# Feed-forward stage reordered: up projection run during the median search and masked afterwards, with new phase order, buffer counts and a PSUM scratch for the search

A Trainium2 kernel in Tile, reviewed for correctness before it was run.

## The reference

~~~python
import numpy as np
import jax
import jax.numpy as jnp
def _softmax(x, axis=-1):
    return jax.nn.softmax(x, axis=axis)
def _gelu(x):
    return jax.nn.gelu(x, approximate=True)
def _silu(x):
    return jax.nn.silu(x)
def _sigmoid(x):
    return jax.nn.sigmoid(x)
def _layernorm(x, axis=-1, eps=1e-05):
    m = jnp.mean(x, axis=axis, keepdims=True)
    v = jnp.var(x, axis=axis, keepdims=True)
    return (x - m) / jnp.sqrt(v + eps)
def _scatter_add(tgt, idx, src, axis=0):
    return tgt.at[idx].add(src)
def _segment_sum(src, seg, n):
    return jax.ops.segment_sum(src, seg, n)
kernel_name = 'mk_perceiver_d1_seqx_r4_887c45'
def setup_inputs(seed: int=0):
    np.random.seed(seed)
    _w = jnp.asarray
    def _rec_inputs():
        import jax
        import jax.numpy as jnp
        _rk = jax.random.key(seed)
        x = -0.0003929 + 0.9999 * jax.random.normal(jax.random.fold_in(_rk, 1), (16, 64, 1024), jnp.float32)
        _lenS = 64 - jax.random.randint(jax.random.fold_in(_rk, 7), (16,), 0, max(1, 64 // 4) + 1, jnp.int32)
        _lenS2 = 1601 - jax.random.randint(jax.random.fold_in(_rk, 8), (16,), 0, max(1, 1601 // 4) + 1, jnp.int32)
        _ctx_1024P = jax.random.normal(jax.random.fold_in(_rk, 11), (16, 16, 256), jnp.float32)
        _ctx_1024c = jax.random.dirichlet(jax.random.fold_in(_rk, 511), 0.3 * jnp.ones((16,), jnp.float32), (16, 1601))
        _ctx_1024t = jnp.einsum('bsk,bkd->bsd', _ctx_1024c, _ctx_1024P)
        _ctx_1024t = _ctx_1024t * jax.lax.rsqrt(jnp.mean(jnp.square(_ctx_1024t)) + 1e-12) * 0.953939
        ctx_1024 = -1.39393e-06 + 0.999914 * (_ctx_1024t + 0.3 * jax.random.normal(jax.random.fold_in(_rk, 611), (16, 1601, 256), jnp.float32))
        _validS = jnp.arange(64)[None, :] < _lenS[:, None]
        _validS2 = jnp.arange(1601)[None, :] < _lenS2[:, None]
        _causal = jnp.tril(jnp.ones((64, 64), dtype=bool))
        mask_SxS2_ff0 = jnp.where(jnp.ones((64, 1601), dtype=bool), 0.0, -1000000000.0).astype(jnp.float32)
        return (x, ctx_1024, mask_SxS2_ff0)
    x, ctx_1024, mask_SxS2_ff0 = _rec_inputs()
    def _L0_xattn_setup():
        import math
        import jax, jax.numpy as jnp
        import numpy as np
        N_HEADS = 32
        N_KV_HEADS = 8
        N_REP = N_HEADS // N_KV_HEADS
        HEAD_DIM = 1024 // N_HEADS
        key = jax.random.key(seed)
        kq, kk, kv = jax.random.split(key, 3)
        B, S, T = (2, 512, 512)
        q = jax.random.normal(kq, (B, S, N_HEADS * HEAD_DIM), dtype=jnp.float32)
        k = jax.random.normal(kk, (B, T, N_KV_HEADS * HEAD_DIM), dtype=jnp.float32)
        v = jax.random.normal(kv, (B, T, N_KV_HEADS * HEAD_DIM), dtype=jnp.float32)
        mask = jnp.zeros((S, T), dtype=jnp.float32)
        return {'q': q, 'k': k, 'v': v, 'start_pos': 0, 'mask': mask}
    _L0_xattn_all = _L0_xattn_setup()
    _L0_xattn_in = {k: v for k, v in _L0_xattn_all.items() if k in ()}
    del _L0_xattn_all
    def _L0_attn_setup():
        import jax, jax.numpy as jnp
        import numpy as np
        K_FACTOR = 0.5
        key = jax.random.key(seed)
        k1, k2, k3, k4 = jax.random.split(key, 4)
        B, S, H, I = (1, 512, 1024, 2752)
        x = jax.random.normal(k1, (B, S, H), dtype=jnp.float32)
        w_gate = jax.random.normal(k2, (I, H), dtype=jnp.float32) * 0.02
        w_up = jax.random.normal(k3, (I, H), dtype=jnp.float32) * 0.02
        w_down = jax.random.normal(k4, (H, I), dtype=jnp.float32) * 0.02
        return {'x': x, 'w_gate': w_gate, 'w_up': w_up, 'w_down': w_down}
    _L0_attn_all = _L0_attn_setup()
    _L0_attn_in = {k: v for k, v in _L0_attn_all.items() if k in ('w_gate', 'w_up', 'w_down')}
    del _L0_attn_all
    def _L0_ffn_setup():
        import jax, jax.numpy as jnp
        import numpy as np
        B_, S, D = (4, 1024, 1024)
        E, R, O = (8, 16, 1024)
        TOP_K = 2
        SCALING = 8.0 / R
        key = jax.random.key(seed)
        ks = jax.random.split(key, 5)
        x = jax.random.normal(ks[0], (B_, S, D), dtype=jnp.float32)
        router_w = jax.random.normal(ks[1], (E, D), dtype=jnp.float32) * (1.0 / np.sqrt(D))
        router_b = jax.random.normal(ks[2], (E,), dtype=jnp.float32) * 0.01
        A = jax.random.normal(ks[3], (E, R, D), dtype=jnp.float32) * (1.0 / np.sqrt(D))
        Bm = jax.random.normal(ks[4], (E, O, R), dtype=jnp.float32) * 0.02
        return {'x': x, 'router_w': router_w, 'router_b': router_b, 'A': A, 'Bm': Bm}
    _L0_ffn_all = _L0_ffn_setup()
    _L0_ffn_in = {k: v for k, v in _L0_ffn_all.items() if k in ('router_w', 'router_b', 'A', 'Bm')}
    del _L0_ffn_all
    return {'x': x, 'ctx_1024': ctx_1024, 'mask_SxS2_ff0': mask_SxS2_ff0, 'L0_attn_w_gate': _L0_attn_in['w_gate'], 'L0_attn_w_up': _L0_attn_in['w_up'], 'L0_attn_w_down': _L0_attn_in['w_down'], 'L0_ffn_router_w': _L0_ffn_in['router_w'], 'L0_ffn_router_b': _L0_ffn_in['router_b'], 'L0_ffn_A': _L0_ffn_in['A'], 'L0_ffn_Bm': _L0_ffn_in['Bm']}
def reference(x, ctx_1024, mask_SxS2_ff0, L0_attn_w_gate, L0_attn_w_up, L0_attn_w_down, L0_ffn_router_w, L0_ffn_router_b, L0_ffn_A, L0_ffn_Bm):
    import jax
    import jax.numpy as jnp
    def _L0_xattn_ref(q, k, v, start_pos, mask):
        import math
        import jax, jax.numpy as jnp
        import numpy as np
        N_HEADS = 32
        N_KV_HEADS = 8
        N_REP = N_HEADS // N_KV_HEADS
        HEAD_DIM = 1024 // N_HEADS
        b, s, _ = q.shape
        t = k.shape[1]
        xq = q.reshape(b, s, N_KV_HEADS, N_REP, HEAD_DIM)
        xk = k.reshape(b, t, N_KV_HEADS, HEAD_DIM)
        xv = v.reshape(b, t, N_KV_HEADS, HEAD_DIM)
        scores = jnp.einsum('bsgrd,btgd->bgrst', xq, xk) / math.sqrt(HEAD_DIM)
        scores = scores + mask
        probs = jax.nn.softmax(scores.astype(jnp.float32), axis=-1).astype(q.dtype)
        out = jnp.einsum('bgrst,btgd->bsgrd', probs, xv)
        return out.reshape(b, s, N_HEADS * HEAD_DIM)
    def _L0_attn_ref(x, w_gate, w_up, w_down):
        import jax, jax.numpy as jnp
        import numpy as np
        K_FACTOR = 0.5
        s = jax.nn.silu(jnp.einsum('bsh,ih->bsi', x, w_gate))
        B, S, I = s.shape
        k = int(K_FACTOR * I)
        _, idx = jax.lax.top_k(-jnp.abs(s), k)
        flat = s.reshape(B * S, I)
        rows = jnp.arange(B * S)[:, None]
        flat = flat.at[rows, idx.reshape(B * S, k)].set(0.0)
        s = flat.reshape(B, S, I)
        s = s * jnp.einsum('bsh,ih->bsi', x, w_up)
        return jnp.einsum('bsi,hi->bsh', s, w_down)
    def _L0_ffn_ref(x, router_w, router_b, A, Bm):
        import jax, jax.numpy as jnp
        import numpy as np
        B_, S, D = (4, 1024, 1024)
        E, R, O = (8, 16, 1024)
        TOP_K = 2
        SCALING = 8.0 / R
        flat = x.reshape(-1, x.shape[-1])
        N = flat.shape[0]
        logits = flat @ router_w.T + router_b
        probs = jax.nn.softmax(logits, axis=-1)
        topv, topi = jax.lax.top_k(probs, TOP_K)
        gates = topv / jnp.sum(topv, axis=-1, keepdims=True)
        w = jnp.zeros((N, E), dtype=flat.dtype).at[jnp.arange(N)[:, None], topi].add(gates)
        h = jnp.einsum('nd,erd->ner', flat, A)
        hw = h * w[:, :, None]
        out = jnp.einsum('ner,eor->no', hw, Bm) * SCALING
        return out.reshape(*x.shape[:-1], O)
    x = x + _L0_xattn_ref(_layernorm(x, axis=-1), ctx_1024, ctx_1024, 0, mask_SxS2_ff0)
    x = x + _L0_attn_ref(_layernorm(x, axis=-1), L0_attn_w_gate, L0_attn_w_up, L0_attn_w_down)
    x = x + _L0_ffn_ref(_layernorm(x, axis=-1), L0_ffn_router_w, L0_ffn_router_b, L0_ffn_A, L0_ffn_Bm)
    return x
_drawn_inputs = setup_inputs
def setup_inputs(seed=0):
    import zlib
    import numpy as np
    out = dict(_drawn_inputs(seed))
    spreads = {'mask_SxS2_ff0': (0.0, 0.8)}
    factors = {'L0_ffn_router_w': 2.84, 'L0_ffn_router_b': 8.0}
    for name, (base, spread) in spreads.items():
        noise = np.random.default_rng([zlib.crc32(name.encode()), seed]).standard_normal(out[name].shape)
        drawn = base * np.exp(spread * noise) if base else spread * noise
        out[name] = jnp.asarray(drawn.astype(out[name].dtype))
    for name, factor in factors.items():
        out[name] = (out[name] * factor).astype(out[name].dtype)
    return out
~~~

## The kernel before

This version passed the check below.

Parts that the change does not touch are left out, as marked.

~~~python
import math
from contextlib import ExitStack
import concourse.bass as bass
import concourse.tile as tile
from concourse import mybir
from concourse.masks import make_identity
from concourse._compat import with_exitstack
F32 = mybir.dt.float32
I32 = mybir.dt.int32
BF16 = mybir.dt.bfloat16
I16 = mybir.dt.int16
U8 = mybir.dt.uint8
AF = mybir.ActivationFunctionType
ALU = mybir.AluOpType
AX = mybir.AxisListType
PSUM = bass.MemoryType.PSUM
P = 128
B, S, D = 16, 64, 1024
T, C = 1601, 256
HD = 32
NT = B * S // P
NTC = (T + P - 1) // P
TL = T - (NTC - 1) * P
PARTS = [(0, 289), (289, 801), (801, 1089), (1089, T)]
NCH = len(PARTS)
I = 2752
IC = 344
NIC = I // IC
NH = D // P
NIB = (I + P - 1) // P
NCC = NIC // 2
NB = NIB // 2
PARTS_D = [(0, 3), (3, 6), (6, 9), (9, NB)]
HC = D // 2
WC = 3 * HC
GW, DW = NCC * (NH // 2) * IC, NB * HC
NU = 16
assert I % 2 == 0
K_ZERO = I // 2
E, R = 8, 16
SCALING = 8.0 / R
EPS = 1e-5
LOWEST = -3.0e38
# ... lines 44 to 58 left out
):
    nc = tc.nc
    const = ctx.enter_context(tc.tile_pool(name="const", bufs=1))
    dram = ctx.enter_context(
        tc.tile_pool(name="dram", bufs=1, space=bass.MemoryType.DRAM)
    )
    small = ctx.enter_context(tc.tile_pool(name="small", bufs=4))
    ident = const.tile([P, P], F32, name="ident")
    make_identity(nc, ident)
    neg_half = const.tile([P, 1], F32, name="neg_half")
# ... lines 69 to 79 left out
    class Norm:
        def __init__(self, xt, name):
            self.xt, self.name = xt, name
            self.st = small.tile([P, 2, 6], F32, tag="st", name=f"st_{name}")
        def half(self, j):
            dve.bn_stats(self.st[:, j, :], self.xt[:, j * 512 : (j + 1) * 512])
        def end(self):
            name = self.name
            mv = small.tile([P, 2], F32, tag="mv", name=f"mv_{name}")
            dve.bn_aggr(mv, self.st)
            ve = small.tile([P, 1], F32, tag="ve", name=f"ve_{name}")
            dve.tensor_scalar(ve, mv[:, 1:2], EPS, None, ALU.add)
            rstd = small.tile([P, 1], F32, tag="rstd", name=f"rstd_{name}")
# ... lines 93 to 95 left out
    def new_pool(stack, name, bufs, side="left", space=bass.MemoryType.SB):
        return stack.enter_context(
            tc.tile_pool(name=name, bufs=bufs, side=side, space=space, reuse_waits="tile")
# ... lines 99 to 111 left out
    ps_s = new_pool(early, "ps_s", 1, "left", PSUM)
    ps_t = new_pool(early, "ps_t", 4, "right", PSUM)
    xs = [dram.tile([P, D], F32, tag=f"xs{i}", name=f"xs{i}") for i in range(NT)]
    ts = [
        dram.tile([4, P, w.shape[2]], F32, tag=f"ts{k}", name=f"ts{k}")
# ... lines 117 to 124 left out
    def sums_in(u):
        (w, _), n = sum_columns(u)
        sums[u] = twp.tile([P, 4, DW // NU], F32, tag="tw", name=f"tw{u}")[:, :, :n]
# ... lines 128 to 137 left out
    def load_x(i, parts=1):
        x[i] = xp.tile([P, D], F32, tag="x", name=f"x{i}")
# ... lines 140 to 142 left out
    mask2 = a1.tile([P, T], F32, name="mask2")
    qT, kv, oT, rs_tok = {}, {}, {}, {}
    def load_kv(b):
        kT = [ktp.tile([P, T], F32, tag="kT", name=f"kT{b}_{h}") for h in range(2)]
        v = [vp.tile([P, NTC, P], F32, tag="v", name=f"v{b}_{h}") for h in range(2)]
        full = (NTC - 1) * P
        for h in range(2):
            rows = ctx_t[b, h * P : (h + 1) * P]
            if b == h == 0:
                for t0, t1 in PARTS:
                    cols = slice(t0, t1)
                    sp_queue.dma_start(kT[h][:, cols], rows[:, cols])
                    for half in range(2):
                        sp_queue.dma_start(
                            mask2[half * S : (half + 1) * S, cols], mask[:, cols]
                        )
            else:
                sp_queue.dma_start(kT[h], rows)
        for h in range(2):
# ... lines 162 to 167 left out
    def scaled_rows(i, norm, engine):
        xn = xnp.tile([P, 2, 4, 4, HD], F32, tag="xn", name=f"xn{i}")
# ... lines 170 to 175 left out
    def turn_queries(i, xn, h):
        if h == 0:
            qT[i] = qtp.tile([P, 2, 2, 4, S], F32, tag="qt", name=f"qt{i}")
        pt = ps_t.tile([P, 4, P], F32, tag="pt", name=f"ptq{i}_{h}")
# ... lines 180 to 186 left out
    class Group:
# ... lines 188 to 191 left out
        def scores(self, c, spare=False):
            b, h, rh = self.b, self.h, self.rh
            if c == 0:
                self.sc = [
                    scp.tile([P, T], F32, tag=f"sc{g}", name=f"sc{g}_{self.name}")
                    for g in range(4)
                ]
                self.mx = small.tile([P, 4, NCH], F32, tag="mx", name=f"mx_{self.name}")
                self.sums = small.tile([P, 4], F32, tag="sums", name=f"sums_{self.name}")
# ... lines 201 to 203 left out
            homes = [[(ps_s, f"ps{g}"), (ps_t, "pt")] for g in range(3)]
            homes.append([(ps_t, "pt"), (ps_o, "po")])
            self.ps = []
            for g in range(4):
                home, tag = homes[g][spare]
                ps = home.tile([P, 512], F32, tag=tag, name=f"ps{g}_{self.name}_{c}")
                self.ps.append(ps)
            for g in range(4):
                rows = slice(g * HD, (g + 1) * HD)
# ... lines 213 to 220 left out
        def masked(self, c, heads=range(4)):
# ... lines 222 to 233 left out
            if c == NCH - 1 and 2 in heads:
                self.nm = small.tile([P, 4], F32, tag="nm", name=f"nm_{self.name}")
# ... lines 236 to 241 left out
        def turn(self, heads):
            copies, rest = [], None
            for g in heads:
                self.pT[g] = ptp.tile([P, NTC, P], F32, tag="pT", name=f"pT{g}_{self.name}")
            parts = [(g, q, q + 4) for g in heads for q in range(0, NTC - 1, 4)]
            for g, c0, c1 in parts + [(g, NTC - 1, NTC) for g in heads]:
# ... lines 248 to 250 left out
                else:
                    pt = ps_t.tile([P, 4, P], F32, tag="pt", name=f"pt{g}_{self.name}_{c0}")
# ... lines 253 to 255 left out
                for c in range(c0, c1):
                    pe.transpose(
                        pt[:w, k + c - c0, :], self.sc[g][:, c * P : c * P + w], ident
                    )
                copies.append(
                    (self.pT[g][:w, c0:c1, :], pt[:w, k : k + c1 - c0, :])
                )
            return copies
        def values(self, c0, c1):
            if c0 == 0:
                self.po = ps_o.tile([P, 512], F32, tag="po", name=f"po_{self.name}")
                self.po = self.po[:, :P]
            po, v = self.po, kv[self.b][1][self.h]
            for c in range(c0, c1):
                w = min(P, T - c * P)
                for g in range(4):
                    pe.matmul(
                        po[g * HD : (g + 1) * HD, :],
                        v[:w, c, g * HD : (g + 1) * HD],
                        self.pT[g][:w, c, :],
# ... lines 276 to 278 left out
        def keep(self):
            i, bb = self.b // 2, self.b % 2
            if bb == 0 and self.h == 0 and self.rh == 0:
                oT[i] = otp.tile([P, 2, 4, 2, S], F32, tag="oT", name=f"oT{i}")
                rs_tok[i] = small.tile([P, 2, 4, 4], F32, tag="rs", name=f"rs{i}")
            act.copy(
                oT[i][:, self.h, 2 * self.rh : 2 * self.rh + 2, bb, :],
                self.po.rearrange("p (r s) -> p r s", r=2),
            )
            for rl in range(2):
# ... lines 289 to 293 left out
    def finish_tile(i, h, home=ps_t, tag="pt"):
        if h == 0:
            att[i] = xnp.tile([P, 2, 4, 4, HD], F32, tag="xn", name=f"att{i}")
        rows = att[i][:, h]
        pt = home.tile([P, 4, P], F32, tag=tag, name=f"pto{i}_{h}")
# ... lines 299 to 319 left out
    warm = ps_t.tile([P, 4, P], F32, tag="pt", name="warm")
# ... lines 321 to 333 left out
    for n in range(ng):
# ... lines 335 to 341 left out
        if n == ng - 3:
            for j in range(2):
                x[j] = xp.tile([P, D], F32, tag="x", name=f"x{j}_f")
                sp_queue.dma_start(x[j], xs[j])
        for d in range(2):
            add = None
            long = (groups[n + 1], 2 * d + 1) if n + 1 < ng and n + d > 0 else None
            short = (groups[n + 1 + d], 2 - 2 * d) if n + 1 + d < ng else None
            if long:
                long[0].scores(long[1])
# ... lines 352 to 356 left out
            copies = group.turn((2 * d, 2 * d + 1))
            on_act = 3 if last else 5
            for copy in copies[:on_act]:
                act.copy(*copy)
# ... lines 361 to 392 left out
            if last:
                xn = first[d].tile([P, D], F32, tag=("xn", "oT")[d], name=f"xn_f{d}")
                norm = Norm(x[d], f"f{d}")
                norm.half(0)
                norm.half(1)
                norm.end()
                dve.tensor_scalar(xn, x[d], norm.mean, norm.rstd, ALU.subtract, ALU.mult)
                first_xn[d] = xn
    early.close()
    ring = new_pool(ffn, "ring", 5)
    hsp = new_pool(ffn, "hS", 3)
    sp = {0: new_pool(ffn, "s0", 2)}
    ps_g = new_pool(ffn, "ps_g", 5, "left", PSUM)
    ps_x = new_pool(ffn, "ps_x", 2, "right", PSUM)
    tmu, tmv = new_pool(ffn, "tmu", 2), new_pool(ffn, "tmv", 3)
    selp = mp = rp = sump = xdp = ra_sb = bm_sb = rb_sb = None
    def attention_over():
        nonlocal selp, mp, rp, sump, xdp, ra_sb, bm_sb, rb_sb
        late.close()
        sp[1] = new_pool(ffn, "s1", 4)
        sump = new_pool(ffn, "S1", 1)
        xdp = new_pool(ffn, "xd", 1)
        selp = new_pool(ffn, "sel", 1)
        mw = new_pool(ffn, "moe_w", 1)
        mp = new_pool(ffn, "moe", 1)
        rp = new_pool(ffn, "route", 2)
        ra_sb = mw.tile([P, NH, E + E * R], F32, name="ra_sb")
        nc.scalar.dma_start(ra_sb, ra)
        bm_sb = mw.tile([E * R, D], F32, name="bm_sb")
        nc.scalar.dma_start(bm_sb, bm)
        rb_sb = mw.tile([P, E], F32, name="rb_sb")
        nc.scalar.dma_start(rb_sb, router_b.to_broadcast([P, E]))
    def px_tile(shape, name):
        return ps_x.tile(shape, F32, tag="px", name=name)
    plan = Plan({"pg": 5, "px": 2, "u": 2, "v": 3, "opening": 1})
    add = plan.add
    s, hS, hs, a = {}, {}, {}, {}
    A11, A12, A22, S1, S2, S3, S4 = range(7)
    A21 = S3
    PRODUCTS = {
        1: (A11, (0, 0)), 2: (A12, (0, 2)), 3: (S4, (0, 3)), 4: (A22, (1, 2)),
        5: (S1, (1, 1)), 6: (S2, (1, 3)), 7: (S3, (1, 0)),
    }
    ORDER = [6, 1, 2, 5, 7, 3, 4]
    def weight_part(k, quarter, c0, c1, name):
        w = ring.tile([P, WC], F32, tag="w", name=name)[:, : c1 - c0]
        summed, q = quarter
        home = ts[k] if summed else (wg, wu, wd)[k]
        nc.sync.dma_start(w, home[q, :, c0:c1])
        return w
    def quad_turned(src, dst, rank, name, after):
        box, px = {}, plan.hold("px")
        def turn():
            pt = px_tile([P, 4, P], f"pt_{name}")
# ... lines 447 to 449 left out
        def copy():
            act.copy(dst(), box["pt"])
        t = add("PE", 0.55, turn, after, rank, takes=px)
        return add("ACT", 0.55, copy, [t], 0, frees=px)
    def normed(rows, xn, rank, name, after, margin=0.0):
        box = {}
        def stats():
            st = small.tile([P, 2, 6], F32, tag="st", name=f"st_{name}")
            for j in range(2):
                dve.bn_stats(st[:, j, :], rows()[:, j * 512 : (j + 1) * 512])
            mv = small.tile([P, 2], F32, tag="mv", name=f"mv_{name}")
            dve.bn_aggr(mv, st)
            ve = small.tile([P, 1], F32, tag="ve", name=f"ve_{name}")
            dve.tensor_scalar(ve, mv[:, 1:2], EPS, None, ALU.add)
            box.update(mv=mv, ve=ve)
        def power():
            rstd = small.tile([P, 1], F32, tag="rstd", name=f"rstd_{name}")
            pool.tensor_tensor(rstd, box["ve"], neg_half, ALU.pow)
            box["rstd"] = rstd
        def scale():
            dve.tensor_scalar(
                xn(), rows(), box["mv"][:, 0:1], box["rstd"], ALU.subtract, ALU.mult
            )
        t = add("DVE", 1.75, stats, after, rank, margin=margin)
        t = add("POOL", 0.6, power, [t], rank)
        return add("DVE", 0.85, scale, [t], rank)
    def widen(k, n, pair, rank, name, first, gated):
        i1, i2 = pair
        done = {i: [None] * NIC for i in pair}
        for c in range(NCC):
            box = {}
            banks = {p: plan.hold("pg") for p in ORDER}
            held_u, opening = plan.hold("u"), plan.hold("opening")
            def unit(p, c=c, box=box):
                factor, quarter = PRODUCTS[p]
# ... lines 485 to 487 left out
                pg = ps_g.tile([P, HC], F32, tag="pg", name=f"pg_{name}_{c}_{p}")
                box[p] = pg[:, :IC]
                for j in range(NH // 2):
                    pe.matmul(
                        box[p], hS[n][:, factor, j, :], w[:, j * IC : (j + 1) * IC],
                        start=(j == 0), stop=(j == NH // 2 - 1),
                    )
            def home(i, half, c=c):
                return s[i][:, (half * NCC + c) * IC : (half * NCC + c + 1) * IC]
            def summed(dst, q0, q1, box=box, c=c, home=home):
                if dst == "u":
                    box[dst] = tmu.tile([P, HC], F32, tag="u", name=f"u_{name}_{c}")[:, :IC]
                elif dst not in box and not gated:
                    box[dst] = home(*dst)
                elif dst not in box:
                    box[dst] = tmv.tile([P, IC], F32, tag="v", name=f"v_{name}_{c}_{dst}")
                if q1:
                    dve.tensor_tensor(box[dst], box[q0], box[q1], ALU.add)
                else:
                    act.copy(box[dst], box[q0])
            def end(dst, box=box, home=home):
                rows = home(*dst)
                if gated:
                    pool.tensor_tensor(rows, rows, box[dst], ALU.mult)
                else:
                    act.activation(rows, rows, AF.Silu)
            def sum_task(args, deps, frees=(), takes=None, engine="DVE", f=summed):
                return add(
                    engine, 0.44, lambda: f(*args), deps, 0, takes=takes, frees=frees
                )
            def ended(dst, dep, frees=None, c=c, f=end):
                i, half = dst
                done[i][half * NCC + c] = add(
                    "POOL" if gated else "ACT", 0.9 if gated else 0.44, lambda: f(dst),
                    [dep] + ([gated[i][c]] if gated else []), 0, frees=frees,
                )
            t = {}
            for j, p in enumerate(ORDER):
                t[p] = add(
                    "PE", 2.32, lambda p=p, f=unit: f(p),
                    first(p) + ([t[ORDER[j - 1]]] if j else []), rank,
                    takes=(banks[p], None if j else opening),
                    frees=opening if p == 7 else None,
                )
            c11, c12, c21, c22 = (i1, 0), (i1, 1), (i2, 0), (i2, 1)
            held = {q: plan.hold("v") if gated else None for q in (c11, c12, c21, c22)}
            t["p1"] = sum_task((c11, 1, None), [t[1]], banks[1], held[c11], "ACT")
            t["u"] = sum_task(("u", 6, c11), [t["p1"], t[6]], banks[6], held_u)
            t["11"] = sum_task((c11, 2, c11), [t["u"], t[2]], banks[2])
            ended(c11, t["11"], held[c11])
            t["12"] = sum_task((c12, 5, "u"), [t["u"], t[5]], (), held[c12])
            t["21"] = sum_task(
# ... lines 540 to 548 left out
    def gate(pair, n, rank, after):
        i1, i2 = pair
        engine, name, cost = (dve, "DVE", 0.62) if n == 0 else (pool, "POOL", 1.25)
        turned = []
        for i in pair:
            def start(i=i):
                s[i] = sp[i % 6 > 1].tile([P, NIB * P], F32, tag="s", name=f"s{i}")
                if i == i1:
                    hS[n] = hsp.tile([P, 7, NH // 2, P], F32, tag="hS", name=f"hS{n}")
                pool.memset(s[i][:, I:], 0.0)
                if i not in first_xn:
                    nc.sync.dma_start(s[i][:, D : 2 * D], xs[i])
            t = add("POOL", 0.1, start, after(i), rank)
            if i not in first_xn:
                t = normed(
                    lambda i=i: s[i][:, D : 2 * D], lambda i=i: s[i][:, :D], min(rank, 2),
                    f"f{i}", [t], 3.0,
                )
            for half, q in enumerate((A11, A12) if i == i1 else (A21, A22)):
                turned.append(
                    quad_turned(
                        lambda i=i, half=half: first_xn.get(i, s[i])[
                            :, half * HC : (half + 1) * HC
                        ],
                        lambda q=q: hS[n][:, q], rank, f"f{i}_{half}", [t],
                    )
                )
        def summed(dst, q0, q1, op):
            return lambda: engine.tensor_tensor(
                *(hS[n][:, q].rearrange("p k t -> p (k t)") for q in (dst, q0, q1)), op
            )
        hs[n] = turned
        t11, t12, t21, t22 = turned
        t1 = add(name, cost, summed(S1, A21, A22, ALU.add), [t21, t22], rank)
        t2 = add(name, cost, summed(S2, S1, A11, ALU.subtract), [t1, t11], rank)
        t3 = add(name, cost, summed(S3, A11, A21, ALU.subtract), [t1, t11], rank)
        t4 = add(name, cost, summed(S4, A12, S2, ALU.subtract), [t2, t12], rank)
        ready = {1: t11, 2: t12, 3: t4, 4: t22, 5: t1, 6: t2, 7: t3}
        return widen(0, n, pair, rank, f"g{n}", lambda p: [ready[p]] + (p == 6) * [t1, t3], None)
    def drop_small(pair, n, gated, after):
        box = {}
        def magnitudes():
            for j, i in enumerate(pair):
                a[j] = selp.tile([P, I], F32, tag=f"a{j}", name=f"a{i}")
                rank = selp.tile([P, I], I16, tag=f"rank{j}", name=f"rank{n}_{j}")
                box[f"rank{j}"], box[f"keep{j}"] = rank, rank.bitcast(BF16)
                dve.tensor_scalar(
                    a[j].bitcast(I32), s[i][:, :I].bitcast(I32), 0x7FFFFFFF, None,
                    ALU.bitwise_and,
                )
            box["junk0"] = selp.tile([P, I], U8, tag="junk0", name=f"junk{n}")
            box["junk1"] = box["rank1"].bitcast(U8)[:, :I]
            cand = small.tile([P, 2], I32, tag="cand", name=f"cand{n}")
            dve.memset(cand, 1 << 30)
            box["cand"] = cand
            box["over"] = small.tile([P, 2], F32, tag="over", name=f"over{n}")
        t = add("DVE", 3.4, magnitudes, gated[pair[0]] + gated[pair[1]] + after, 1)
        for bit in range(30, -1, -1):
            def below():
                dve.tensor_scalar(
                    box["junk0"], a[0], box["cand"][:, 0:1].bitcast(F32),
                    float(-K_ZERO), ALU.is_lt, ALU.add,
                    accum_out=box["over"][:, 0:1],
                )
            def signs():
                act.activation(
                    box["junk1"], a[1], AF.Sign, bias=box["cand"][:, 1:2].bitcast(F32),
                    scale=-1.0, accum_out=box["over"][:, 1:2],
                )
            def settle(bit=bit):
                gone = small.tile([P, 2], I32, tag="gone", name=f"gone{n}_{bit}")
                dve.tensor_scalar(
                    gone, box["over"], 0.0, float(1 << bit), ALU.is_ge, ALU.mult
                )
                cand = small.tile([P, 2], I32, tag="cand", name=f"cand{n}_{bit}")
                dve.scalar_tensor_tensor(
                    cand, box["cand"], (1 << bit) >> 1, gone,
                    ALU.bitwise_or, ALU.bitwise_xor,
                )
                box["cand"] = cand
                box["over"] = small.tile([P, 2], F32, tag="over", name=f"over{n}_{bit}")
# ... lines 630 to 632 left out
        def one_short():
            short = small.tile([P, 1], F32, tag="short", name=f"short{n}")
# ... lines 635 to 639 left out
            step = small.tile([P, 1], I32, tag="step", name=f"step{n}")
            dve.tensor_scalar(step, short, 0.0, None, ALU.is_lt)
            dve.tensor_tensor(thr1, thr1, step, ALU.add)
        t = add("DVE", 3.5, one_short, [t], 2)
        kept = {}
        for j, i in enumerate(pair):
            def balance(j=j):
                b = small.tile([P, 1], F32, tag="bal", name=f"bal{n}_{j}")
# ... lines 648 to 652 left out
            def ranks(j=j):
                thr = box["cand"][:, j : j + 1].bitcast(F32)
                eq = box["junk0"]
                dve.tensor_scalar(eq, a[j], thr, None, ALU.is_equal)
                dve.tensor_tensor_scan(box[f"rank{j}"], eq, eq, 0.0, ALU.add, ALU.max)
            def keep(j=j):
                rank, eq = box[f"rank{j}"], box["junk0"]
                thr = box["cand"][:, j : j + 1].bitcast(F32)
                ties = small.tile([P, 1], F32, tag="ties", name=f"ties{n}_{j}")
# ... lines 662 to 671 left out
            t = add("DVE", 6.4, keep, [t, tb[j]], 2)
            kept[i] = []
            for c in range(NCC):
                def zero(c=c, i=i, j=j):
                    rows, keep = (
                        q[:, :I].rearrange("p (h c) -> p h c", h=2)[
                            :, :, c * IC : (c + 1) * IC
                        ]
                        for q in (s[i], box[f"keep{j}"])
                    )
                    pool.tensor_tensor(rows, rows, keep, ALU.mult)
                kept[i].append(add("POOL", 1.8, zero, [t], 0))
        return kept, t
    def turned(pair, rank, upped):
        done = {i: [] for i in pair}
        for q in range(0, NIB, 4):
            n = min(4, NIB - q)
            chunks = range(q * P // IC, min(NIC - 1, ((q + n) * P - 1) // IC) + 1)
            for i in pair:
                box, px = {}, plan.hold("px")
                def turn(q=q, n=n, i=i, box=box):
                    pt = px_tile([P, 4, P], f"ptd_{i}_{q}")
# ... lines 694 to 703 left out
                t = add(
                    "PE", 0.12 * n + 0.1, turn, [upped[i][c] for c in chunks], rank, takes=px
                )
                done[i] += [add("ACT", 0.52, copy, [t], 0, frees=px)] * n
        return done
    def down(pair, n, rank, turns):
        i1, i2 = pair
        box = {}
        banks = {p: plan.hold("pg") for p in PRODUCTS}
        held_u, opening = plan.hold("u"), plan.hold("opening")
        def rows(quarter, j):
            b0, b1 = PARTS_D[j]
            if quarter == S1:
                return box["S1"][:, b0 * P : b1 * P]
            i, half = {
                A11: (i1, 0), S2: (i1, 0), A12: (i1, 1), S4: (i1, 1), S3: (i2, 0),
                A22: (i2, 1),
            }[quarter]
            return s[i][:, (half * NB + b0) * P : (half * NB + b1) * P]
        def turned(i, half, j):
            b0, b1 = PARTS_D[j]
            return turns[i][half * NB + b0 : half * NB + b1]
        def summed(j, dst, q0, q1, op):
            if dst == S1 and "S1" not in box:
                box["S1"] = sump.tile([P, NB * P], F32, tag="S1", name=f"S1_{n}")
            pool.tensor_tensor(rows(dst, j), rows(q0, j), rows(q1, j), op)
        def unit(p, j):
            quarter, weight = PRODUCTS[p]
            b0, b1 = PARTS_D[j]
            if j == 0:
                box[p] = ps_g.tile([P, HC], F32, tag="pg", name=f"pd_{n}_{p}")
            if p == 1 and j == 0:
                for i in pair:
                    x[i] = xdp.tile([P, D], F32, tag=f"x{i % 2}", name=f"xd{i}")
                    nc.sync.dma_start(x[i], xs[i])
            w = weight_part(2, weight, b0 * HC, b1 * HC, f"w_d{n}_{p}_{j}")
            for b in range(b0, b1):
# ... lines 741 to 744 left out
                )
        def task(engine, cost, f, args, deps, rank=0, **kw):
            return add(engine, cost, lambda: f(*args), deps, rank, **kw)
        def sum_tasks(dst, q0, q1, op, deps):
            return [
                task("POOL", 1.0, summed, (j, dst, q0, q1, op), deps(j), rank)
                for j in range(len(PARTS_D))
            ]
        def start_u():
            box["u"] = tmu.tile([P, HC], F32, tag="u", name=f"u_d{n}")
# ... lines 755 to 760 left out
        sums = {
            5: sum_tasks(
                S1, A21, A22, ALU.add, lambda j: turned(i2, 0, j) + turned(i2, 1, j)
            )
        }
        sums[7] = sum_tasks(
            S3, A11, A21, ALU.subtract, lambda j: [sums[5][j]] + turned(i1, 0, j)
        )
        t, parts = {}, []
        def product(p, ready):
            t[p] = []
            for j, (b0, b1) in enumerate(PARTS_D):
                deps = ready(j) + parts[-1:]
                t[p].append(
                    task(
                        "PE", 0.865 * (b1 - b0), unit, (p, j), deps, rank,
                        takes=() if j else (banks[p], opening if p == 1 else None),
                        frees=opening if (p, j) == (6, 0) else None,
                    )
                )
                parts.append(t[p][-1])
        product(1, lambda j: turned(i1, 0, j))
        sums[6] = sum_tasks(
            S2, S1, A11, ALU.subtract, lambda j: [t[1][j], sums[5][j], sums[7][j]]
# ... lines 785 to 787 left out
        product(6, lambda j: [sums[6][j]])
        product(2, lambda j: turned(i1, 1, j))
        sums[3] = sum_tasks(
            S4, A12, S2, ALU.subtract, lambda j: [t[2][j], t[6][j], sums[6][j]]
        )
        product(3, lambda j: [sums[3][j]])
        product(4, lambda j: turned(i2, 1, j))
        rows_of = {11: (i1, 0), 12: (i1, 1), 21: (i2, 0), 22: (i2, 1)}
        ends = {}
        def added(q, what, frees=(), engine="DVE"):
            deps = ([ends[q]] if q in ends else []) + t[what][-1:]
            ends[q] = task(
                engine, 0.6 if engine == "DVE" else 1.25, to_x,
                (*rows_of[q], what, dve if engine == "DVE" else pool), deps, frees=frees,
            )
        added(11, 1)
# ... lines 804 to 806 left out
        added(21, 7, banks[7])
        t["p1"] = task("ACT", 0.52, start_u, (), t[1] + [ends[11]], frees=banks[1], takes=held_u)
        t["u"] = [task("DVE", 0.6, end_u, (), t[6] + [t["p1"]], frees=banks[6])]
        for q in (12, 21, 22):
            added(q, "u", held_u if q == 22 else (), "POOL")
        added(11, 2, banks[2])
        added(12, 3, banks[3])
        added(21, 4, banks[4])
        return {i1: [ends[11], ends[12]], i2: [ends[22], ends[21]]}
    def experts(i, after):
        box = {}
        def row(name, width=E):
            return rp.tile([P, width], F32, tag=name, name=f"{name}_{i}")
# ... lines 820 to 827 left out
        def logits():
            pl = px_tile([P, E + E * R], f"pl{i}")
            for k in range(NH):
                pe.matmul(
                    pl, h3T()[:, k, :], ra_sb[:, k, :],
                    start=(k == 0), stop=(k == NH - 1),
                )
            box["pl"] = pl
        def biased():
            lg, nm = row("lg"), row("nm", 1)
            dve.tensor_tensor(lg, box["pl"][:, :E], rb_sb, ALU.add)
            dve.tensor_reduce(nm, lg, AX.X, ALU.max, negate=True)
            box.update(lg=lg, nm=nm)
# ... lines 841 to 853 left out
        def weigh():
            wt = row("wt")
            dve.tensor_tensor(wt, box["p"], box["sel"], ALU.mult)
            hw = mp.tile([P, E, R], F32, tag="hw", name=f"hw{i}")
# ... lines 858 to 864 left out
        def normaliser():
            den, rden, norm = row("den", 1), row("rden", 1), row("norm", 1)
            dve.tensor_reduce(den, box["wt"], AX.X, ALU.add)
            dve.reciprocal(rden, den)
            dve.tensor_scalar(norm, rden, SCALING, None, ALU.mult)
            box["norm"] = norm
        def turn():
# ... lines 872 to 874 left out
        def copy():
            hwT = mp.tile([E * R, P], F32, tag="hwT", name=f"hwT{i}")
            act.copy(hwT, box["ph"])
            box["hwT"] = hwT
        t = normed(lambda: x[i], lambda: s[i][:, :D], 1, f"m{i}", after)
        copies, pl, ph = [], plan.hold("px"), plan.hold("px")
        for g in range(2):
            copies.append(
                quad_turned(
                    lambda g=g: s[i][:, g * HC : (g + 1) * HC],
                    lambda g=g: h3T()[:, 4 * g : 4 * g + 4, :], 0, f"m{i}_{g}", [t],
                )
            )
        tl = add("PE", 2.1, logits, copies, 0, takes=pl)
        tb = add("DVE", 0.4, biased, [tl], 1)
        te = add("ACT", 0.6, exponentials, [tb], 0)
        t = add("DVE", 2.1, choose, [tb], 1)
        t = add("DVE", 0.5, weigh, [te, t], 1, frees=pl)
        add("DVE", 0.6, normaliser, [t], 1)
        t = add("PE", 0.2, turn, [t], 0, takes=ph)
        t = add("ACT", 0.3, copy, [t], 0, frees=ph)
        done = []
        for j in range(2):
            cols = slice(j * 512, (j + 1) * 512)
            py = plan.hold("px")
            def back(j=j, cols=cols):
                py = px_tile([P, 512], f"py{i}_{j}")
                pe.matmul(py, box["hwT"], bm_sb[:, cols], start=True, stop=True)
                box["py", j] = py
            def result(j=j, cols=cols):
                dve.scalar_tensor_tensor(
                    s[i][:, cols], box["py", j], box["norm"], x[i][:, cols],
                    ALU.mult, ALU.add,
                )
                nc.sync.dma_start(out[i * P : (i + 1) * P, cols], s[i][:, cols])
            tb = add("PE", 0.9, back, [t], 0, takes=py)
            done.append(add("DVE", 0.7, result, [tb], 0, frees=py))
        return done
    pairs = [(i, i + 1) for i in range(0, NT, 2)]
    order = ["g0", "g1", "g2", "u0", "d0", "u1", "g3", "d1", "u2", "d2", "u3", "d3"]
    rank = {name: 10 + 10 * j for j, name in enumerate(order)}
    gated = [gate(pairs[0], 0, rank["g0"], lambda i: [])]
    t = add("PE", 2.9, lambda: groups[-1].values(0, NTC), [], rank["g0"] - 5)
    t = add("ACT", 0.3, lambda: groups[-1].keep(), [t], 0)
    def end():
        for h in range(2):
            copy, add = finish_tile(NT - 1, h, ps_x, "px")
            act.copy(*copy)
            add()
        nc.sync.dma_start(xs[NT - 1], x[NT - 1])
        attention_over()
    over = add("PE", 1.1, end, [t] + hs[0], rank["g0"] - 5)
    gated += [gate(pairs[n], n, rank[f"g{n}"], lambda i: [over]) for n in (1, 2)]
    ends, chosen = {}, []
    for n, pair in enumerate(pairs):
        kept, t = drop_small(pair, n, gated[n], chosen)
        chosen = [t]
        upped = widen(
            1, n, pair, rank[f"u{n}"], f"u{n}",
            lambda p, kept=kept, i=pair[0]: kept[i][:1], kept,
        )
        turns = turned(pair, rank[f"u{n}"] - 1, upped)
        downed = down(pair, n, rank[f"d{n}"], turns)
        for i in pair:
            ends[i] = experts(i, downed[i])
        if n == 0:
            gated.append(
                gate(pairs[3], 3, rank["g3"], lambda i: ends[i - 6])
            )
    plan.run()
class Plan:
    class Hold:
        def __init__(self, kind):
            self.kind, self.freed_by = kind, None
    class Task:
        def __init__(self, engine, cost, emit, deps, rank, takes, margin):
            self.engine, self.cost, self.emit = engine, cost, emit
            self.deps, self.rank, self.takes, self.margin = list(deps), rank, takes, margin
            self.end = None
    def __init__(self, buffers):
        self.buffers, self.tasks = buffers, []
        self.hold = self.Hold
    def add(self, engine, cost, emit, deps, rank, takes=None, frees=None, margin=0.0):
        holds, frees = (
            [hold for hold in (h if isinstance(h, tuple) else (h,)) if hold]
            for h in (takes, frees)
        )
        task = self.Task(engine, cost, emit, deps, rank, holds, margin)
        for hold in frees:
            hold.freed_by = task
        self.tasks.append(task)
        return task
    def run(self):
        hop = 0.1
        waiting = {e: [] for e in ("PE", "DVE", "ACT", "POOL")}
        for n, task in enumerate(self.tasks):
            task.key = (task.rank, n)
            waiting[task.engine].append(task)
        for tasks in waiting.values():
            tasks.sort(key=lambda task: task.key)
# ... lines 975 to 977 left out
        def done(task, engine):
            hops = hop * (task.engine != engine)
            return task.end is not None and task.end + hops <= now + 1e-9
        def free_of(hold):
            held, count = taken[hold.kind], self.buffers[hold.kind]
            return len(held) < count or done(held[-count].freed_by, "")
        while left:
            started = False
            for engine, tasks in waiting.items():
                if free[engine] > now:
                    continue
                for task in tasks:
                    if not all(done(d, engine) for d in task.deps):
                        continue
                    if task.margin and any(d.end + task.margin > now for d in task.deps):
                        continue
                    if not all(free_of(hold) for hold in task.takes):
                        continue
                    for hold in task.takes:
                        taken[hold.kind].append(hold)
                    task.emit()
                    task.end = free[engine] = now + task.cost
# ... lines 1000 to 1003 left out
            if not started:
                later = [t for t in free.values() if t > now + 1e-9]
                now = min(later + [now + hop]) if later else now + hop
def kernel(
    x,
# ... lines 1009 to 1017 left out
):
# ... lines 1019 to 1027 left out
    def wide(w):
        w = np.asarray(w).reshape(2, NCC, IC, 2, NH // 2, P)
        return w.transpose(3, 0, 5, 1, 4, 2).reshape(4, P, GW)
    laid_out = {
# ... lines 1032 to 1044 left out
    for name, a in laid_out.items():
# ... lines 1046 to 1048 left out
        args.append(nc.dram_tensor(f"in_{name}_dram", a.shape, dt, kind="ExternalInput").ap())
    args.append(nc.dram_tensor("out_0_dram", (B * S, D), F32, kind="ExternalOutput").ap())
# ... lines 1051 to 1055 left out
~~~

## The change

The up projection used to wait until the zeroing of half of each row of the gate had begun. It now starts as soon as the magnitudes have been copied into `a`, so TensorE works during the 31-step threshold search, and the keep mask is multiplied in afterwards. Phases are re-ranked so that each pair's up projection follows its gate closely. That lets `hS` shrink to two buffers under a new plan hold, and the weight ring grows to six. The search's `gone` flags move to a PSUM tile, so the settling instruction no longer takes two SBUF inputs while GpSimd is busy.

~~~diff
--- before.py
+++ after.py
@@ -398,36 +398,37 @@
                 norm.end()
                 dve.tensor_scalar(xn, x[d], norm.mean, norm.rstd, ALU.subtract, ALU.mult)
                 first_xn[d] = xn
     early.close()
-    ring = new_pool(ffn, "ring", 5)
-    hsp = new_pool(ffn, "hS", 3)
+    ring = new_pool(ffn, "ring", 6)
+    hsp = new_pool(ffn, "hS", 2)
     sp = {0: new_pool(ffn, "s0", 2)}
     ps_g = new_pool(ffn, "ps_g", 5, "left", PSUM)
     ps_x = new_pool(ffn, "ps_x", 2, "right", PSUM)
     tmu, tmv = new_pool(ffn, "tmu", 2), new_pool(ffn, "tmv", 3)
-    selp = mp = rp = sump = xdp = ra_sb = bm_sb = rb_sb = None
+    selp = mp = rp = sump = xdp = ra_sb = bm_sb = rb_sb = marks = None
     def attention_over():
-        nonlocal selp, mp, rp, sump, xdp, ra_sb, bm_sb, rb_sb
+        nonlocal selp, mp, rp, sump, xdp, ra_sb, bm_sb, rb_sb, marks
         late.close()
         sp[1] = new_pool(ffn, "s1", 4)
         sump = new_pool(ffn, "S1", 1)
         xdp = new_pool(ffn, "xd", 1)
         selp = new_pool(ffn, "sel", 1)
         mw = new_pool(ffn, "moe_w", 1)
         mp = new_pool(ffn, "moe", 1)
         rp = new_pool(ffn, "route", 2)
+        marks = ps_o.tile([P, 512], F32, tag="po", name="marks").bitcast(I32)
         ra_sb = mw.tile([P, NH, E + E * R], F32, name="ra_sb")
         nc.scalar.dma_start(ra_sb, ra)
         bm_sb = mw.tile([E * R, D], F32, name="bm_sb")
         nc.scalar.dma_start(bm_sb, bm)
         rb_sb = mw.tile([P, E], F32, name="rb_sb")
         nc.scalar.dma_start(rb_sb, router_b.to_broadcast([P, E]))
     def px_tile(shape, name):
         return ps_x.tile(shape, F32, tag="px", name=name)
-    plan = Plan({"pg": 5, "px": 2, "u": 2, "v": 3, "opening": 1})
+    plan = Plan({"pg": 5, "px": 2, "u": 2, "v": 3, "hS": 2, "opening": 1})
     add = plan.add
-    s, hS, hs, a = {}, {}, {}, {}
+    s, hS, held_h, hs, a = {}, {}, {}, {}, {}
     A11, A12, A22, S1, S2, S3, S4 = range(7)
     A21 = S3
     PRODUCTS = {
         1: (A11, (0, 0)), 2: (A12, (0, 2)), 3: (S4, (0, 3)), 4: (A22, (1, 2)),
@@ -518,17 +519,20 @@
             def ended(dst, dep, frees=None, c=c, f=end):
                 i, half = dst
                 done[i][half * NCC + c] = add(
                     "POOL" if gated else "ACT", 0.9 if gated else 0.44, lambda: f(dst),
-                    [dep] + ([gated[i][c]] if gated else []), 0, frees=frees,
+                    [dep] + (gated or []), 0, frees=frees,
                 )
             t = {}
             for j, p in enumerate(ORDER):
                 t[p] = add(
                     "PE", 2.32, lambda p=p, f=unit: f(p),
                     first(p) + ([t[ORDER[j - 1]]] if j else []), rank,
                     takes=(banks[p], None if j else opening),
-                    frees=opening if p == 7 else None,
+                    frees=(
+                        opening if p == 7 else None,
+                        held_h[n] if (k, c, p) == (1, NCC - 1, 4) else None,
+                    ),
                 )
             c11, c12, c21, c22 = (i1, 0), (i1, 1), (i2, 0), (i2, 1)
             held = {q: plan.hold("v") if gated else None for q in (c11, c12, c21, c22)}
             t["p1"] = sum_task((c11, 1, None), [t[1]], banks[1], held[c11], "ACT")
@@ -557,9 +561,17 @@
                     hS[n] = hsp.tile([P, 7, NH // 2, P], F32, tag="hS", name=f"hS{n}")
                 pool.memset(s[i][:, I:], 0.0)
                 if i not in first_xn:
                     nc.sync.dma_start(s[i][:, D : 2 * D], xs[i])
-            t = add("POOL", 0.1, start, after(i), rank)
+            if i == i1:
+                held_h[n] = plan.hold("hS")
+            t = add(
+                "POOL", 0.1, start, after(i), rank,
+                takes=held_h[n] if i == i1 else None,
+            )
+            if i == i2:
+                t.deps.append(began)
+            began = t
             if i not in first_xn:
                 t = normed(
                     lambda i=i: s[i][:, D : 2 * D], lambda i=i: s[i][:, :D], min(rank, 2),
                     f"f{i}", [t], 3.0,
@@ -584,9 +596,9 @@
         t3 = add(name, cost, summed(S3, A11, A21, ALU.subtract), [t1, t11], rank)
         t4 = add(name, cost, summed(S4, A12, S2, ALU.subtract), [t2, t12], rank)
         ready = {1: t11, 2: t12, 3: t4, 4: t22, 5: t1, 6: t2, 7: t3}
         return widen(0, n, pair, rank, f"g{n}", lambda p: [ready[p]] + (p == 6) * [t1, t3], None)
-    def drop_small(pair, n, gated, after):
+    def drop_small(pair, n, gated, after, up):
         box = {}
         def magnitudes():
             for j, i in enumerate(pair):
                 a[j] = selp.tile([P, I], F32, tag=f"a{j}", name=f"a{i}")
@@ -602,8 +614,9 @@
             dve.memset(cand, 1 << 30)
             box["cand"] = cand
             box["over"] = small.tile([P, 2], F32, tag="over", name=f"over{n}")
         t = add("DVE", 3.4, magnitudes, gated[pair[0]] + gated[pair[1]] + after, 1)
+        upped = up([t])
         for bit in range(30, -1, -1):
             def below():
                 dve.tensor_scalar(
                     box["junk0"], a[0], box["cand"][:, 0:1].bitcast(F32),
@@ -615,9 +628,9 @@
                     box["junk1"], a[1], AF.Sign, bias=box["cand"][:, 1:2].bitcast(F32),
                     scale=-1.0, accum_out=box["over"][:, 1:2],
                 )
             def settle(bit=bit):
-                gone = small.tile([P, 2], I32, tag="gone", name=f"gone{n}_{bit}")
+                gone = marks[:, 2 * bit : 2 * bit + 2]
                 dve.tensor_scalar(
                     gone, box["over"], 0.0, float(1 << bit), ALU.is_ge, ALU.mult
                 )
                 cand = small.tile([P, 2], I32, tag="cand", name=f"cand{n}_{bit}")
@@ -679,9 +692,11 @@
                         ]
                         for q in (s[i], box[f"keep{j}"])
                     )
                     pool.tensor_tensor(rows, rows, keep, ALU.mult)
-                kept[i].append(add("POOL", 1.8, zero, [t], 0))
+                deps = [t, upped[i][c], upped[i][NCC + c]]
+                kept[i].append(add("POOL", 1.8, zero, deps, 0))
+            kept[i] = kept[i] * 2
         return kept, t
     def turned(pair, rank, upped):
         done = {i: [] for i in pair}
         for q in range(0, NIB, 4):
@@ -910,9 +925,9 @@
             tb = add("PE", 0.9, back, [t], 0, takes=py)
             done.append(add("DVE", 0.7, result, [tb], 0, frees=py))
         return done
     pairs = [(i, i + 1) for i in range(0, NT, 2)]
-    order = ["g0", "g1", "g2", "u0", "d0", "u1", "g3", "d1", "u2", "d2", "u3", "d3"]
+    order = ["g0", "u0", "g1", "d0", "u1", "g2", "d1", "u2", "g3", "d2", "u3", "d3"]
     rank = {name: 10 + 10 * j for j, name in enumerate(order)}
     gated = [gate(pairs[0], 0, rank["g0"], lambda i: [])]
     t = add("PE", 2.9, lambda: groups[-1].values(0, NTC), [], rank["g0"] - 5)
     t = add("ACT", 0.3, lambda: groups[-1].keep(), [t], 0)
@@ -926,15 +941,14 @@
     over = add("PE", 1.1, end, [t] + hs[0], rank["g0"] - 5)
     gated += [gate(pairs[n], n, rank[f"g{n}"], lambda i: [over]) for n in (1, 2)]
     ends, chosen = {}, []
     for n, pair in enumerate(pairs):
-        kept, t = drop_small(pair, n, gated[n], chosen)
+        kept, t = drop_small(
+            pair, n, gated[n], chosen,
+            lambda t: widen(1, n, pair, rank[f"u{n}"], f"u{n}", lambda p: t, t),
+        )
         chosen = [t]
-        upped = widen(
-            1, n, pair, rank[f"u{n}"], f"u{n}",
-            lambda p, kept=kept, i=pair[0]: kept[i][:1], kept,
-        )
-        turns = turned(pair, rank[f"u{n}"] - 1, upped)
+        turns = turned(pair, rank[f"d{n}"] - 1, kept)
         downed = down(pair, n, rank[f"d{n}"], turns)
         for i in pair:
             ends[i] = experts(i, downed[i])
         if n == 0:
~~~

## The check

The check is the build for the chip, then a run in the instruction-level simulator with its race detector on. The run must end, and the outputs must be finite and agree with the reference within bounds. The ways it can end:

A. it passes
B. a data race: two accesses to the same memory (SBUF, PSUM or DRAM) that nothing orders, a PSUM bank conflict among them
C. a semaphore race: a wait that different increments can meet, or an increment or clear that is not ordered with a wait and can change what the wait sees
D. deadlock or hang: instructions wait on each other for ever, whether the build finds the cycle, the simulator stops, or the run times out
E. NaN or inf turns up in an output or on the way
F. wrong values: finite, but they differ from the reference by more than the check allows
G. a read of memory that was never written or still holds another tile's data, or an access out of bounds
H. the build refuses the kernel: no space, an operand or instruction that the hardware rules do not allow, or a check of the builder such as low-precision accumulation
I. the chip stops the program with an error

## The review, before the run

**Order of mask and product.** The result was silu·keep·up and is now silu·up·keep, which is the same value. The selection must see the values before the up product. `magnitudes` copies |s| into `a[j]`, and `upped = up([t])` makes every up product and every `ended` task depend on that task. The visible search code and the `ranks` and `keep` closures use `a[j]` and `box`, not `s`. Safe.

**Mask indices.** `zero(c)` covers columns c of both halves. It now waits on `upped[i][c]` and `upped[i][NCC + c]`, which are exactly those two chunks. `turned` indexes chunks 0 to 7. `kept[i] * 2` has 8 entries, and entry c+4 is the task that zeroed chunk c+4. The in-place transposes therefore wait on every chunk they cover.

**hS, two slots.** `start` of i1 takes the hold. It is freed by `(k, c, p) == (1, NCC - 1, 4)`, and 4 is last in `ORDER`, so this is the final reader in u{n}.
- g0 and g1 take the two slots, g2 waits for the end of u0, and g3 for the end of u1.
- u0 needs only g0, and u1 needs g1 and the choice of pair 0. Neither needs g2 or g3, so there is no cycle.
- g1 precedes g2 by rank. g3 also waits on `ends[0]`, long after u0.
- `t.deps.append(began)` keeps i2 behind a delayed i1.
- Every `freed_by` is set before `plan.run()`. `add` accepts the tuple in `frees` and drops None.

**Bank and v/u holds.** The opening hold still lets only one product group be between products 6 and 7. Banks 3 and 4 of an older group are released by sums that need no further bank. The `ended` tasks depend on less than before (`magnitudes`, already done), so v slots free sooner.

**Single-buffer `rank1`.** `signs` of pair n+1 first writes the slot that `zero` of pair n still reads as `keep`. The plan does not order these; Tile's slot release does. The previous version also allowed this overlap, since `chosen` is the keep task. What is new is that `zero` also waits for u{n}.
- For pair 0, u0 takes 28 × 2.32 ≈ 65 µs, against more than 100 µs of search.
- For later pairs, magnitudes n+1 waits for g{n+1}, ranked after u{n} on the same engine.
- The up work should therefore be emitted first, and no up product needs the later search.

**`marks`.** 31 × 2 = 62 int32 columns fit in a 512-column bank. The writes are 4 bytes wide, as the Trainium skill's PSUM page requires. `scalar_tensor_tensor` has one PSUM input, `gone`, and `cand` stays in SBUF. Both accesses are on VectorE, each column is written before it is read, and no matmul uses the bank after `keep()`. Powers of two up to 2^30 are exact on conversion to int32. `settle` runs after `attention_over`, as `selp.tile` already required.

**Is `ps_o` still open?** `marks` is allocated after `late.close()`, and the line that creates `ps_o` is not shown. The PSUM count is 5 + 2 + 1 = 8 banks. `ps_g` and `ps_x` were opened after `ps_o` on the two sides, so closing `ps_o` with `late` would remove a pool beneath a live one. It most likely lives in a longer stack. This is the place that deserves the least trust.

**SBUF space.** The ring gains 6144 B per partition and hS loses 14336 B, so the footprint falls.

**s and x slots.** s6 and s7 still wait for `ends[0]` and `ends[1]`. `x{i % 2}` is reused only a whole search later.

**Closures.** `n` and `pair` in the lambda are used at once, `marks` is nonlocal, and `held_h` is looked up only for k = 1.

**Numerics.** The same fp32 products and sums are used, and a finite product times 0 is 0.

A 80%, B 2%, C 1%, D 6%, E 1%, F 3%, G 2%, H 5%, I 0%.

Forecast: A.

## The result

The version passed the check.

## An earlier try

An earlier version of this change deadlocked:

~~~text
DeadlockException: Deadlock detected!
Tile hS2_14097 (needed by I-14437, InstTensorCopy from kernel.py::76) is waiting for a slot of tag 'hS' of pool 'hS' (bufs=2); all of that tag's slots are held by hS0_14004, hS1_14089.
Tile pt_f5_0_14439 (needed by I-14440, InstMatmult from kernel.py::76) is waiting for a slot of tag 'px' of pool 'ps_x' (bufs=2); all of that tag's slots are held by pt_f4_0_14426, pt_f4_1_14431.
Tile w_u0_0_4_14518 (needed by I-14519, InstDMACopy from kernel.py::442) is waiting for a slot of tag 'w' of pool 'ring' (bufs=6); all of that tag's slots are held by w_u0_0_1_14455, w_u0_0_2_14470, w_u0_0_3_14510, w_u0_0_5_14486, w_u0_0_6_14447, w_u0_0_7_14496.
Tile s6_15834 (needed by I-15837, InstDMACopy from kernel.py::561) is waiting for a slot of tag 's' of pool 's0' (bufs=2); all of that tag's slots are held by s0_14003, s1_14006.
Tile xd2_16378 (needed by I-16379, InstDMACopy from kernel.py::742) is waiting for a slot of tag 'x0' of pool 'xd' (bufs=1); all of that tag's slots are held by xd0_15306.
Tile xd3_16380 (needed by I-16381, InstDMACopy from kernel.py::742) is waiting for a slot of tag 'x1' of pool 'xd' (bufs=1); all of that tag's slots are held by xd1_15308.
[cut]
~~~

From that version to this one:

~~~diff
--- before.py
+++ after.py
@@ -419,21 +419,21 @@
         marks = ps_o.tile([P, 512], F32, tag="po", name="marks").bitcast(I32)
         ra_sb = mw.tile([P, NH, E + E * R], F32, name="ra_sb")
         nc.scalar.dma_start(ra_sb, ra)
         bm_sb = mw.tile([E * R, D], F32, name="bm_sb")
         nc.scalar.dma_start(bm_sb, bm)
         rb_sb = mw.tile([P, E], F32, name="rb_sb")
         nc.scalar.dma_start(rb_sb, router_b.to_broadcast([P, E]))
     def px_tile(shape, name):
         return ps_x.tile(shape, F32, tag="px", name=name)
-    plan = Plan({"pg": 5, "px": 2, "u": 2, "v": 3, "opening": 1})
+    plan = Plan({"pg": 5, "px": 2, "u": 2, "v": 3, "hS": 2, "opening": 1})
     add = plan.add
-    s, hS, hs, a = {}, {}, {}, {}
+    s, hS, held_h, hs, a = {}, {}, {}, {}, {}
     A11, A12, A22, S1, S2, S3, S4 = range(7)
     A21 = S3
     PRODUCTS = {
         1: (A11, (0, 0)), 2: (A12, (0, 2)), 3: (S4, (0, 3)), 4: (A22, (1, 2)),
         5: (S1, (1, 1)), 6: (S2, (1, 3)), 7: (S3, (1, 0)),
     }
     ORDER = [6, 1, 2, 5, 7, 3, 4]
     def weight_part(k, quarter, c0, c1, name):
         w = ring.tile([P, WC], F32, tag="w", name=name)[:, : c1 - c0]
@@ -522,19 +522,22 @@
                     "POOL" if gated else "ACT", 0.9 if gated else 0.44, lambda: f(dst),
                     [dep] + (gated or []), 0, frees=frees,
                 )
             t = {}
             for j, p in enumerate(ORDER):
                 t[p] = add(
                     "PE", 2.32, lambda p=p, f=unit: f(p),
                     first(p) + ([t[ORDER[j - 1]]] if j else []), rank,
                     takes=(banks[p], None if j else opening),
-                    frees=opening if p == 7 else None,
+                    frees=(
+                        opening if p == 7 else None,
+                        held_h[n] if (k, c, p) == (1, NCC - 1, 4) else None,
+                    ),
                 )
             c11, c12, c21, c22 = (i1, 0), (i1, 1), (i2, 0), (i2, 1)
             held = {q: plan.hold("v") if gated else None for q in (c11, c12, c21, c22)}
             t["p1"] = sum_task((c11, 1, None), [t[1]], banks[1], held[c11], "ACT")
             t["u"] = sum_task(("u", 6, c11), [t["p1"], t[6]], banks[6], held_u)
             t["11"] = sum_task((c11, 2, c11), [t["u"], t[2]], banks[2])
             ended(c11, t["11"], held[c11])
             t["12"] = sum_task((c12, 5, "u"), [t["u"], t[5]], (), held[c12])
             t["21"] = sum_task(
@@ -553,19 +556,27 @@
         turned = []
         for i in pair:
             def start(i=i):
                 s[i] = sp[i % 6 > 1].tile([P, NIB * P], F32, tag="s", name=f"s{i}")
                 if i == i1:
                     hS[n] = hsp.tile([P, 7, NH // 2, P], F32, tag="hS", name=f"hS{n}")
                 pool.memset(s[i][:, I:], 0.0)
                 if i not in first_xn:
                     nc.sync.dma_start(s[i][:, D : 2 * D], xs[i])
-            t = add("POOL", 0.1, start, after(i), rank)
+            if i == i1:
+                held_h[n] = plan.hold("hS")
+            t = add(
+                "POOL", 0.1, start, after(i), rank,
+                takes=held_h[n] if i == i1 else None,
+            )
+            if i == i2:
+                t.deps.append(began)
+            began = t
             if i not in first_xn:
                 t = normed(
                     lambda i=i: s[i][:, D : 2 * D], lambda i=i: s[i][:, :D], min(rank, 2),
                     f"f{i}", [t], 3.0,
                 )
             for half, q in enumerate((A11, A12) if i == i1 else (A21, A22)):
                 turned.append(
                     quad_turned(
                         lambda i=i, half=half: first_xn.get(i, s[i])[
~~~

## Why

**`hS` with two slots.** This is the place that decides, and the earlier try shows what breaks. In code order, going by the printed numbers, hS0 (14004), hS1 (14089) and hS2 (14097) come first. Then come pt_f4_0 (14426), pt_f4_1 (14431), the copy I-14437, pt_f5_0 (14439) with I-14440, and only then u0's weights, from w_u0_0_6 (14447) on.

- I-14437 writes hS2 first and waits for a slot held by hS0 and hS1.
- Until the f4 copies run, pt_f4_0 and pt_f4_1 keep both `px` slots, so I-14440 on TensorE waits.
- hS0 is released only after its last readers, the products of u0, which stand behind I-14440 in code order.

Six u0 weights filled the ring and none was released, which fits TensorE being stuck at I-14440. That step is an inference: the message names no wait for those products, and it is cut. The waits for w_u0_0_4, s6, xd2 and xd3 then read as consequences.

The earlier plan had budgets for `pg`, `px`, `u`, `v` and the opening, but none for `hS`. It could therefore emit g2's turns before u0, as if its copies could run. With three buffers this did no harm: g0, g1 and g2 had a slot each, and g3 waits on `ends[i - 6]`.

This version gives the plan `"hS": 2`. `start` of i1 has `takes=held_h[n] if i == i1 else None`. The hold is freed at `(k, c, p) == (1, NCC - 1, 4)`; 4 is last in `ORDER`. So g2's `start`, and the turns that depend on it, are emitted after u0's last product, and g3's after u1's. u0 and u1 need neither g2 nor g3, so no cycle forms.

`t.deps.append(began)` closes a gap that the hold opens. Without it, i2's turns could be emitted while i1 still waits, and `lambda q=q: hS[n][:, q]` would find no entry (not run).

**Selection before the up product.** `upped = up([t])` hands the `magnitudes` task to the products and to `ended`, through `[dep] + (gated or [])`. So `a[j]` holds |silu| before `s` is overwritten. Without that dependency the search could rank |silu·up| and drop other elements (not run).

**Mask after the product.** `deps = [t, upped[i][c], upped[i][NCC + c]]` names both halves that `zero` touches. The transposes now wait only on `kept`, so without these two entries one could be emitted before an up product and give wrong values (not run). `kept[i] = kept[i] * 2` supplies the eight entries that the chunk index, up to 7, needs; four would end in an index error (not run).

**`rank1`.** `box["junk1"]` and the keep mask share a buffer across pairs. `zero` of pair n reads it and `signs` of pair n+1 writes it; Tile's slot wait orders them. `zero` now also waits for u{n}, whose products do not depend on the later search. Their copies share ScalarE with `signs`, so u{n} must also be emitted before that search, as the ranks intend; the pass shows that the wait ends.

**`marks`.** 31 steps use 62 of 512 int32 columns. VectorE alone writes and reads them, and `scalar_tensor_tensor` takes one PSUM input. The pass shows that `ps_o.tile` still works after `late.close()`; the line that makes the pool is left out.

**Space.** `hS` gives back 14336 B per partition and the ring takes 6144 B.

**Not settled.** The earlier try and this version differ only in the hold, its release and the `began` dependency. No run separates these, so the part that each plays rests on reading the code. No time was shown, so the gain is not shown either.

## On a chip

The simulator pass does not say whether the reordering or the PSUM scratch saves time on a chip. The Trainium skill's SBUF page says a VectorE instruction with two SBUF inputs contends with GpSimd reads, which supports moving `gone` to PSUM, but nothing shown measures it here. By the code, `marks` is touched by VectorE alone once `keep()` has read the bank, so no other engine meets it there.

## The review in hindsight

The forecast was right. The deciding step was the `hS` count: "g2 waits for the end of u0, and g3 for the end of u1", followed by the check that "u0 needs only g0". That is the ordering the earlier try lacked. The review also saw what `t.deps.append(began)` does, though not the missing `hS` entry that it prevents.

It did not say what the hold protects against. The path from a blocked `hS` copy through the two `px` slots to TensorE is missing, and with it the reason why Tile's own slot wait would not have been enough.

The place it trusted least, `ps_o` after `late.close()`, held. That doubt was fair, since the pool's line is left out. The figure of more than 100 µs for the search was given without working. The conclusion there rests on u{n} being emitted before the later search, which the ranks favour as well as that number.

## What to carry to other kernels

When a hand-written plan emits the code and a pool loses a buffer, check that the plan has a budget for that pool; Tile's slot wait alone can close a cycle. Follow a blocked first write back through the buffers its producer holds, to see whether an in-order engine stops ahead of the work that would free the slot. Release the budget at the last reader in emission order, and make every task that uses the buffer depend on the task that takes it.
